# A change to a kernel

A Trainium2 kernel in Tile for eight cores. Each change is traced through the code before it is run; then its result is given, and at the end why.

## The inputs

From the reference program:

~~~python
kernel_name = 'mk_adaln_d1_jaxref_r8_db7c1e'
~~~

The reference program's inputs, by name, type and shape, before any split over the cores:

~~~text
L0_attn_x: bfloat16 [16, 256, 128]
L0_attn_Wqkv: bfloat16 [128, 384]
L0_attn_bqkv: bfloat16 [384]
L0_attn_Wln: bfloat16 [128, 128]
L0_attn_bln: bfloat16 [128]
L0_ffn_Wqkv: bfloat16 [6, 128, 3072]
L0_ffn_q_scale: bfloat16 [6, 64]
L0_ffn_k_scale: bfloat16 [6, 64]
L0_ffn_Wo: bfloat16 [6, 1024, 128]
L0_ffn_ln_g: bfloat16 [6, 128]
L0_ffn_ln_b: bfloat16 [6, 128]
L0_ffn_W1: bfloat16 [6, 128, 682]
L0_ffn_b1: bfloat16 [6, 682]
L0_ffn_W2: bfloat16 [6, 341, 128]
L0_ffn_b2: bfloat16 [6, 128]
L0_c: bfloat16 [16, 128]
L0_wmod: bfloat16 [128, 768]
~~~

## The kernel

This version passes the check below. Parts that the changes do not touch are left out, as marked.

~~~python
import math
import ml_dtypes
import numpy as np
import concourse.bass as bass
import concourse.tile as tile
from concourse import mybir
BF = mybir.dt.bfloat16
F32 = mybir.dt.float32
I32 = mybir.dt.int32
ACT = mybir.ActivationFunctionType
OP = mybir.AluOpType
AX = mybir.AxisListType
DEPTH = 6
# ... lines 14 to 19 left out
def _rot_tables():
    half = np.arange(0, 64, 2, dtype=np.float64)
    inv = 1.0 / 10000.0 ** (half / 64)
# ... lines 23 to 38 left out
def _consts():
# ... lines 40 to 45 left out
    one = np.ones((128, 1))
# ... lines 47 to 64 left out
def schedule(ops, slots, preopen=(), lag=0.0, stats=None, hold=0.0, beta=0.0):
# ... lines 66 to 72 left out
    for o in ops:
        for d in o["deps"]:
            users[d].append(o["i"])
# ... lines 76 to 86 left out
    while ready or pend:
        best = None
        for i, t in ready.items():
# ... lines 90 to 96 left out
            st = max(t, free_at[e], now)
            if e == "A" and o["table"] and table not in (None, o["table"]):
                st_ = st + SWITCH
            else:
                st_ = st
            key = (st_ + beta * prio[i], prio[i])
            if best is None or key < best[0]:
                best = (key, i, st, st_)
        nxt = min(pend)[0] if pend else None
        if best is None or (nxt is not None and nxt <= best[3]):
# ... lines 107 to 112 left out
            for u in users[i]:
                same = ops[u]["e"] == ops[i]["e"]
                arrive[u] = max(arrive[u], f + (SAME[ops[i]["e"]] if same else LAT) + (2000 if ops[i]["e"] == "S" else 0))
# ... lines 116 to 119 left out
        _, i, st, st_ = best
# ... lines 121 to 125 left out
        if e == "A" and o["table"]:
# ... lines 127 to 132 left out
        pend.append((f, i))
        order.append((st_, len(order), i))
# ... lines 135 to 137 left out
def kernel(tc, ins, outs):
    nc = tc.nc
    out = outs[0]
    V, A, G, T, S = nc.vector, nc.scalar, nc.gpsimd, nc.tensor, nc.sync
# ... lines 142 to 144 left out
    with ExitStack() as es:
        P = lambda name, bufs, **k: es.enter_context(tc.tile_pool(name=name, bufs=bufs, **k))
        one = P("one", 1)
        wts = P("wts", 2)
        dbl = P("dbl", 2)
        sml = P("sml", 4)
        psW = P("psW", 3, space=bass.MemoryType.PSUM)
        psN = P("psN", 2, space=bass.MemoryType.PSUM)
        def wide(shape):
            return psW.tile(shape, F32, name="wide", tag="wide")
        def pa(shape, dt=F32):
            return psN.tile(shape, dt, name="nar", tag="nar")
        def pt(shape, dt=BF):
            return pa(shape, dt)
        fr_cm = tc.tile_pool(name="front", bufs=1)
        fr = fr_cm.__enter__()
        cst = one.tile([128, cst_d.shape[1]], BF, name="cst")
        S.dma_start(out=cst[:], in_=cst_d[:, :])
        I = cst[:, 0:128]
        NI = cst[:, 128:256]
        CEN = cst[:, 256:384]
        SEL = cst[:, 384:386]
        MEAN = cst[:, 386:387]
        ONE = cst[:, 387:388]
# ... lines 169 to 173 left out
        xt = fr.tile([128, 2, 2, 128], BF, name="xt")
        S.dma_start(out=xt[:], in_=x_in[:, :, :].rearrange("b (p t) f -> p b t f", t=2))
        rowsa = fr.tile([128, 128], BF, name="rowsa")
        V.memset(rowsa[:], 0.0)
        rows = fr.tile([128, 128], BF, name="rows")
# ... lines 179 to 181 left out
        def addrow(key, src, n, w=128, col=0, new=True, eng=None):
# ... lines 183 to 185 left out
            (eng or S).dma_start(out=rows[r0[key] : r0[key] + n, col : col + w], in_=src)
        wmod = fr.tile([128, 768], BF, name="wmod")
        wa = fr.tile([128, 384], BF, name="wa")
        bqk = fr.tile([1, 384], BF, name="bqk")
        wln = fr.tile([128, 128], BF, name="wln")
        A.dma_start(out=rowsa[0:2, :], in_=ins["L0_c"][:, :])
        A.dma_start(out=wmod[:], in_=ins["L0_wmod"][:, :])
        S.dma_start(out=wa[:], in_=ins["L0_attn_Wqkv"][:, :])
        S.dma_start(out=bqk[:], in_=ins["L0_attn_bqkv"][:].unsqueeze(0))
        A.dma_start(out=rowsa[2:5, :], in_=ins["L0_attn_bqkv"][:].rearrange("(a b) -> a b", a=3))
        A.dma_start(out=rowsa[5:6, :], in_=ins["L0_attn_bln"][:].unsqueeze(0))
        S.dma_start(out=wln[:], in_=ins["L0_attn_Wln"][:, :])
        def load_w(l):
            wq = wts.tile([128, 3072], BF, name="wq", tag="wq")
            S.dma_start(out=wq[:], in_=ins["L0_ffn_Wqkv"][l])
            wo = wts.tile([128, 8, 128], BF, name="wo", tag="wo")
            S.dma_start(out=wo[:], in_=ins["L0_ffn_Wo"][l].rearrange("(p r) c -> r p c", r=128))
            w1 = wts.tile([128, 2 * DI], BF, name="w1", tag="w1")
            S.dma_start(out=w1[:], in_=ins["L0_ffn_W1"][l])
            w2 = wts.tile([128, 3, 128], BF, name="w2", tag="w2")
            G.memset(w2[0:1, 2, :], 0.0)
            S.dma_start(out=w2[0:114, 0:2, :], in_=ins["L0_ffn_W2"][l, 0:228].rearrange("(c r) d -> r c d", r=114))
            S.dma_start(out=w2[1:114, 2, :], in_=ins["L0_ffn_W2"][l, 228:341])
# ... lines 209 to 216 left out
            for c, (o, n) in enumerate(CH):
                addrow("b1%d%d" % (half, c), ins["L0_ffn_b1"][:, half * DI + o : half * DI + o + n], DEPTH, n)
        W = {0: load_w(0)}
        rot = one.tile([128, 160, 128], BF, name="rot")
        for i in range(5):
            S.dma_start(out=rot[:, 32 * i : 32 * i + 32, :], in_=rot_d[:, 4096 * i : 4096 * i + 4096].rearrange("p (s c) -> p s c", c=128))
        def rsqrt_steps(ss, n, res, tag):
            d = {}
            def seed0():
                d["y"] = sml.tile([128, n], I32, name="yi", tag="yi" + tag)
                V.tensor_scalar(d["y"][:], ss().bitcast(I32), 1, None, op0=OP.logical_shift_right)
            def seed1():
                V.tensor_scalar(d["y"][:], d["y"][:], -1, 0x5F3759DF, op0=OP.mult, op1=OP.add)
                d["y"] = d["y"][:].bitcast(F32)
            def square():
                d["t"] = sml.tile([128, n], F32, name="t0", tag="t0" + tag)
                V.tensor_tensor(d["t"][:], d["y"], d["y"], op=OP.mult)
            def times():
                V.tensor_tensor(d["t"][:], d["t"][:], ss(), op=OP.mult)
            def poly():
                V.scalar_tensor_tensor(d["t"][:], d["t"][:], -10.0 / 3.0, d["t"][:], op0=OP.add, op1=OP.mult)
            def last():
                V.scalar_tensor_tensor(res(), d["t"][:], 5.0, d["y"], op0=OP.add, op1=OP.mult)
            return [seed0, seed1, square, times, poly, last]
# ... lines 241 to 246 stand in the diff
        V.tensor_copy(pva[:], pa_ps[:, 0:6])
# ... lines 248 to 253 stand in the diff
        V.tensor_copy(s_hi[:], silu[:])
        s_lo = fr.tile([128, 2], BF, name="s_lo")
        V.tensor_tensor(s_lo[:], silu[:], s_hi[:], op=OP.subtract)
        mod_ps = pa([128, 12])
        for j in range(6):
            T.matmul(mod_ps[:, 2 * j : 2 * j + 2], lhsT=wmod[:, 128 * j : 128 * j + 128], rhs=s_hi[:], start=True, stop=False)
            T.matmul(mod_ps[:, 2 * j : 2 * j + 2], lhsT=wmod[:, 128 * j : 128 * j + 128], rhs=s_lo[:], start=False, stop=True)
        mod = one.tile([128, 6, 2], F32, name="mod")
        V.tensor_copy(mod[:].rearrange("p a b -> p (a b)"), mod_ps[:])
        sc1 = one.tile([128, 2, 2], F32, name="sc1")
        for i, j in enumerate((1, 4)):
            V.tensor_scalar(sc1[:, i, :], mod[:, j, :], 1.0, None, op0=OP.add)
        gat = one.tile([128, 2, 2], F32, name="gat")
        sgn = fr.tile([128, 2, 2], F32, name="sgn")
        for i, j in enumerate((2, 5)):
            V.tensor_scalar(sgn[:, i, :], mod[:, j, :], 0.0, 2.0, op0=OP.is_ge, op1=OP.mult)
            V.tensor_scalar(sgn[:, i, :], sgn[:, i, :], -1.0, None, op0=OP.add)
            V.tensor_tensor(gat[:, i, :], mod[:, j, :], sgn[:, i, :], op=OP.mult)
            V.scalar_tensor_tensor(gat[:, i, :], gat[:, i, :], 0.25, sgn[:, i, :], op0=OP.max, op1=OP.mult)
        wm = sml.tile([128, 2], F32, name="wm")
        V.tensor_reduce(wm[:], wa[:, 0:256].rearrange("p (a b) -> p a b", b=128), axis=AX.X, op=OP.add)
        V.tensor_scalar(wm[:], wm[:], 1.0 / 128, None, op0=OP.mult)
        wc = fr.tile([128, 256], BF, name="wc")
        bm = sml.tile([1, 2], F32, name="bm")
        V.tensor_reduce(bm[:, 1:2], bqk[:, 128:256], axis=AX.X, op=OP.add)
        V.tensor_scalar(bm[:, 1:2], bm[:, 1:2], 1.0 / 128, None, op0=OP.mult)
        bc = fr.tile([1, 384], BF, name="bc")
        V.tensor_copy(bc[:, 256:384], bqk[:, 256:384])
        for i in range(2):
            V.tensor_scalar(wc[:, 128 * i : 128 * i + 128], wa[:, 128 * i : 128 * i + 128], wm[:, i : i + 1], None, op0=OP.subtract)
# ... lines 284 to 309 stand in the diff
        V.tensor_scalar(gb[:], gat[:, 0, :], BLN, None, op0=OP.mult)
        perm = lambda t, b: t[:, 256 * b : 256 * b + 256].rearrange("p (c t) -> p t c", t=2)
        for b in range(2):
# ... lines 313 to 403 stand in the diff
        V.tensor_scalar(qsg[:], qsg[:], -1.0, None, op0=OP.add)
        qsc = one.tile([128, 2 * DEPTH], F32, name="qsc")
        V.tensor_tensor(qsc[:], qk_col, qsg[:], op=OP.mult)
        V.scalar_tensor_tensor(qsc[:], qsc[:], 1e-8, qsg[:], op0=OP.max, op1=OP.mult)
        qin = one.tile([128, 2 * DEPTH], F32, name="qin")
        V.tensor_tensor(qin[:], qsc[:], qsc[:], op=OP.mult)
        V.reciprocal(qin[:], qin[:])
        V.tensor_scalar(qin[:], qin[:], 64.0 / 9.0, None, op0=OP.mult)
        gain = one.tile([128, DEPTH], F32, name="gain")
        V.tensor_scalar(gain[:], pv[:, r0["g"] : r0["g"] + DEPTH], 0.375, None, op0=OP.mult)
        sc2 = one.tile([128, 2], F32, name="sc2")
# ... lines 415 to 421 stand in the diff
        vbd = [one.tile([128, 4, 2, 2, 512], BF, name="vbd%d" % b) for b in range(2)]
        khx = one.tile([128, 16, 4, 96], BF, name="khx")
        G.memset(khx[:, :, 0, 0:32], 0.0)
        for b in range(2):
            G.memset(xs[0][b][64:128, 0:1], 0.0)
            G.memset(xb1[b][:, 0:1], 0.0)
            for i in range(2):
                G.memset(vbd[b][64 * i : 64 * i + 64, :, :, 1 - i, :], 0.0)
                G.memset(vbd[b][64 * i : 64 * i + 32, 0, 0, i, :], 0.0)
        def evac(eng, dst, src):
            if eng == "A":
# ... lines 433 to 461 stand in the diff
        def op(eng, ns, fn, r=(), w=(), take=(), give=(), table=None, b=0, kind=None):
            i = len(ops)
            deps = set()
            for k in r:
                deps.update(last_w.get(k, ()))
            for k in w:
                deps.update(readers.get(k, ()))
                deps.update(last_w.get(k, ()))
            for k in r:
                readers.setdefault(k, []).append(i)
            for k in w:
                if readers.get(k):
                    last_w[k] = [i]
                    readers[k] = []
                else:
                    last_w.setdefault(k, []).append(i)
            ops.append(dict(kind=kind, bonus=BONUS.get(kind, 0.0), e=eng, ns=ns, fn=fn, deps=deps, take=take, give=give, table=table, b=b, i=i))
        def pick(kind, default, cost):
            e = CHOICE.get(kind, default)
            return e, cost[e]
        D = {}
        SLOTS = dict(wide=3, nar=2, sq=4, pr=2, pT=2, o=2, ln=2, w=2)
        def act(n, ap=0):
            return 60 + 0.833 * n + 93 * ap
# ... lines 486 to 489 left out
        def project(l, b):
            B = "%d.%d." % (l, b)
            xa = xs[0][b]
            chain = []
            for r, role in enumerate("kq"):
# ... lines 495 to 497 left out
                for hf in range(2):
                    K = B + role + str(hf)
                    hs = slice(4 * hf, 4 * hf + 4)
                    def f1(K=K, wof=wof, hf=hf):
                        ps = D[K] = wide([128, 4, 256])
# ... lines 503 to 505 left out
                    eR, nR = pick("raw%s%d%d" % (role, hf, b), "A", {"A": act(1024, 1), "V": dve(1024)})
                    def f2(K=K, hs=hs, ci=ci, raw=raw, eR=eR):
                        if eR == "A":
                            A.activation(raw[:, hs, :], D[K][:], ACT.Copy, scale=qsc[:, ci : ci + 1])
                        else:
                            V.tensor_scalar(raw[:, hs, :], D[K][:], qsc[:, ci : ci + 1], None, op0=OP.mult)
                    eng, nS = pick("sq%s%d%d" % (role, hf, b), "V", {"V": 600, "G": 2060})
                    def f3(K=K, hs=hs, raw=raw, eng=eng):
                        sq = D[K + "sq"] = tl(sqp, [128, 4, 256], BF, "sq")
                        (G if eng == "G" else V).tensor_tensor(sq[:], raw[:, hs, :], raw[:, hs, :], op=OP.mult)
                    op("T", 4 * 131, f1, [("xs0", b), ("w", l)], [K + "ps"], take=[("wide", K)], b=b, kind="proj%s%d%d" % (role, hf, b))
                    op(eR, nR, f2, [K + "ps"], [("raw", role, hf, b)], give=[("wide", K)], b=b, kind="raw%s%d%d" % (role, hf, b))
                    op(eng, nS, f3, [("raw", role, hf, b)] + chain, [K + "sq"], take=[("sq", K)], b=b, kind="sq%s%d%d" % (role, hf, b))
                    chain = [K + "sq"]
                def f4(ci=ci, B=B, role=role):
                    ss_ps = D[B + "ss" + role] = pa([128, 2, 16])
                    for p in range(8):
                        sq = D[B + role + str(p // 4) + "sq"]
                        for t in range(2):
                            T.matmul(ss_ps[:, t, 2 * p : 2 * p + 2], lhsT=sq[:, p % 4, 128 * t : 128 * t + 128], rhs=sel2[:, ci, :], start=True, stop=True)
                Ks = [B + role + str(hf) for hf in range(2)]
                op("T", 16 * 30, f4, [K + "sq" for K in Ks], [B + "ss" + role], take=[("nar", B + "ss" + role)], give=[("sq", K) for K in Ks], b=b, kind="ss%s%d" % (role, b))
                norm(l, b, role)
            for gg in range(2):
                K = B + "v" + str(gg)
                def f1(K=K, gg=gg):
                    ps = D[K] = wide([128, 2, 512])
# ... lines 533 to 541 left out
                eV, nV = pick("v%d%d" % (gg, b), "A", {"A": act(1024), "V": dve(1024)})
                def f2(K=K, gg=gg, eV=eV):
                    evac(eV, vs[b][:, 2 * gg : 2 * gg + 2], D[K][:])
                op("T", 600, f1, [("xs0", b), ("w", l)], [K + "ps"], take=[("wide", K)], b=b, kind="projv%d%d" % (gg, b))
                op(eV, nV, f2, [K + "ps"], [("v", b, gg)], give=[("wide", K)], b=b, kind="v%d%d" % (gg, b))
            def f3():
                for e in range(2):
                    r = 64 * e
                    S.dma_start(out=vbd[b][r : r + 64, :, 1, e, :], in_=vs[b][r : r + 64])
                    S.dma_start(out=vbd[b][r : r + 32, 1:4, 0, e, :], in_=vs[b][r + 32 : r + 64, 0:3])
                    S.dma_start(out=vbd[b][r + 32 : r + 64, :, 0, e, :], in_=vs[b][r : r + 32])
            op("S", 2500, f3, [("v", b, 0), ("v", b, 1)], [("vbd", b)], b=b)
        def norm(l, b, role):
# ... lines 555 to 558 left out
            def f1():
                ss = D[B + "sss" + role] = sml.tile([128, 32], F32, name="ss", tag="ss")
                V.tensor_scalar(ss[:], D[B + "ss" + role][:].rearrange("p a b -> p (a b)"), 64.0 / 9.0 * 1e-24, None, op0=OP.max)
            op("V", 105, f1, [B + "ss" + role], [Kr + "0"], give=[("nar", B + "ss" + role)], b=b, kind="rs%s%d" % (role, b))
            steps = rsqrt_steps(lambda: D[B + "sss" + role][:], 32, lambda: rn[:].rearrange("p a b -> p (a b)"), "n%d" % b)
            for n, f in enumerate(steps):
                op("V", 105, f, [Kr + str(n)], [Kr + str(n + 1)] + ([("rn", role, b)] if n == 5 else []), b=b, kind="rs%s%d" % (role, b))
            for hf in range(2):
                K = B + "tb" + role + str(hf)
                hs = slice(4 * hf, 4 * hf + 4)
                def f2(K=K, hf=hf):
                    tb = D[K] = pt([128, 4, 256])
                    for p in range(4):
                        for t in range(2):
                            for e in range(2):
                                h = 8 * hf + 2 * p + e
                                T.transpose(tb[64 * e : 64 * e + 64, p, 128 * t : 128 * t + 128], rn[:, t, h : h + 1].broadcast_to([128, 64]), I)
# ... lines 576 to 579 left out
        def rotate(l):
            B = "%d." % l
            for role, tab, s0, chunks in (("k", 32, -32, 6), ("q", 96, 0, 4)):
                src = rawj[role][:].rearrange("p a (g s) -> p (a g) s", s=64)
                src3 = rawj[role][:].rearrange("p a (b u s) -> p (a b) u s", b=2, s=64)
                dep = [("hat", role, hf, b) for hf in range(2) for b in range(2)]
                for c in range(chunks):
                    K = B + "rot" + role + str(c)
                    ext = role == "k" and c < 2
                    n = 48 if ext else 64
                    eng, nE = pick("rev%s%d" % (role, c), "VA"[c % 2], {"A": act(16 * n), "V": dve(16 * n)})
                    def f1(K=K, c=c, src=src, src3=src3, tab=tab, s0=s0, ext=ext):
                        ps = D[K] = wide([128, 16, 64])
                        for s in range(16):
# ... lines 594 to 596 left out
                            else:
                                T.matmul(ps[:, s, :], lhsT=rot[:, tab + pos, :], rhs=src[:, :, pos], start=True, stop=True)
                    def f2(K=K, c=c, role=role, ext=ext, eng=eng):
                        ps = D[K]
                        cs = slice(16 * c, 16 * c + 16)
# ... lines 602 to 607 left out
                    op("T", 16 * 33, f1, dep, [K], take=[("wide", K)], b=2, kind="rot%s%d" % (role, c))
                    op(eng, nE, f2, [K], [("r", role)], give=[("wide", K)], b=2, kind="rev%s%d" % (role, c))
        def attend(l, b, t):
# ... lines 611 to 613 left out
            def f1():
                s_ps = D[B + "s"] = wide([128, 2, 8, 64])
                for p in range(8):
                    for e in range(2):
                        pr = slice(64 * e, 64 * e + 64)
# ... lines 619 to 627 left out
                for e in range(2):
                    pr = slice(64 * e, 64 * e + 64)
                    T.matmul(s_ps[:, e], lhsT=PICK[t][pr], rhs=MASK[pr].unsqueeze(1).broadcast_to([64, 8, 64]), start=False, stop=True)
            def f2():
                mx = D[B + "mx"] = sml.tile([128, 2, 8], BF, name="mx", tag="mx")
                V.tensor_reduce(mx[:].rearrange("p a b -> p (a b)"), D[B + "s"][:].rearrange("p a b k -> p (a b) k"), axis=AX.X, op=OP.max)
            def f3():
                for e in range(2):
                    T.matmul(D[B + "s"][:, e], lhsT=NI, rhs=D[B + "mx"][:, e].unsqueeze(2).broadcast_to([128, 8, 64]), start=False, stop=True, skip_group_check=True)
            def f4():
                pr_sb = D[B + "pr"] = tl(dbl, [128, 8, 128], BF, "pr_sb")
                A.activation(pr_sb[:].rearrange("p a (e k) -> p e a k", e=2), D[B + "s"][:], ACT.Exp)
            def f5():
                p_T = D[B + "p_T"] = pt([128, 8, 128])
                for c in range(8):
                    T.transpose(p_T[:, c, :], D[B + "pr"][:, c, :], I)
            U = "%d%d" % (t, b)
            eP, nP = pick("pT" + U, "V", {"A": act(1024), "V": dve(1024, 0.52)})
            eO, nO = pick("oT" + U, "A", {"A": act(1024), "V": dve(1024, 0.52)})
            def f6():
                pT = D[B + "pT"] = tl(dbl, [128, 8, 128], BF, "pT")
                evac(eP, pT[:], D[B + "p_T"][:])
            def f7():
                den = D[B + "den"] = pa([128, 16])
                for p in range(8):
                    T.matmul(den[:, 2 * p : 2 * p + 2], lhsT=D[B + "pT"][:, p, :], rhs=SEL, start=True, stop=True)
            def f8():
                rd = D[B + "rd"] = sml.tile([128, 16], F32, name="rd", tag="rd")
                V.reciprocal(rd[:], D[B + "den"][:])
            def f9():
                o_ps = D[B + "o"] = wide([128, 8, 2, 64])
                pT = D[B + "pT"]
                for p in range(8):
                    for j in range(4):
                        jr = slice(32 * j, 32 * j + 32)
                        T.matmul(
                            o_ps[jr, p],
# ... lines 665 to 669 left out
            def f10():
                o_sb = D[B + "osb"] = tl(dbl, [128, 16, 64], BF, "o_sb")
                V.tensor_tensor(o_sb[:], D[B + "o"][:].rearrange("p i h d -> p (i h) d"), D[B + "rd"][:].unsqueeze(2).broadcast_to([128, 16, 64]), op=OP.mult)
            def f11():
                o_T = D[B + "o_T"] = pt([128, 8, 128])
                for c in range(8):
                    T.transpose(o_T[:, c, :], D[B + "osb"][:, 2 * c : 2 * c + 2, :].rearrange("p a b -> p (a b)"), I)
            def f12():
                evac(eO, oTs[b][:, :, 128 * t : 128 * t + 128], D[B + "o_T"][:])
            op("T", 790, f1, [("r", "k"), ("r", "q")], [B + "s"], take=[("wide", B + "s")], b=b, kind="S" + U)
            op("V", dve(1024), f2, [B + "s"], [B + "mx"], b=b, kind="mx" + U)
            op("T", 530, f3, [B + "mx"], [B + "s2"], b=b, kind="ni" + U)
            op("A", act(1024), f4, [B + "s2"], [B + "pr"], take=[("pr", B)], give=[("wide", B + "s")], table="exp", b=b, kind="exp" + U)
# ... lines 683 to 686 left out
            op("T", 720, f9, [B + "pT", B + "den", ("vbd", b)], [B + "o"], take=[("wide", B + "o")], give=[("pT", B)], b=b, kind="av" + U)
            op("V", dve(1024), f10, [B + "o", B + "rd"], [B + "osb"], take=[("o", B)], give=[("wide", B + "o")], b=b, kind="o" + U)
            op("T", 530, f11, [B + "osb"], [B + "o_T"], take=[("nar", B + "o_T")], give=[("o", B)], b=b, kind="OT" + U)
            op(eO, nO, f12, [B + "o_T"], [("oT", b, t)], give=[("nar", B + "o_T")], b=b, kind="oT" + U)
        def shift_ops(i, b):
            def f1():
                A.copy(xs[i][b][0:64, :], xT[b][0:64, :])
            def f2():
                G.tensor_copy(xs[i][b][64:128, 1:256], xT[b][64:128, 0:255])
            op("A", act(256), f1, [("xT", b)], [("xs%d" % i, b)], b=b, kind="sh%d" % b)
            op("G", 340, f2, [("xT", b)], [("xs%d" % i, b)], b=b, kind="sh%d" % b)
        def ffn(l, b):
            B = "%d.%d." % (l, b)
            def f1():
                y_ps = D[B + "y"] = pa([128, 256])
                for p in range(8):
                    T.matmul(y_ps[:], lhsT=W[l][1][:, p, :], rhs=oTs[b][:, p, :], start=(p == 0), stop=(p == 7))
            def f2():
                V.tensor_tensor(xb1[b][:, 1:257], D[B + "y"][:], xT[b][:], op=OP.add)
            def f2b():
                V.tensor_tensor(xT[b][:], D[B + "y"][:], xT[b][:], op=OP.add)
            op("T", 8 * 131, f1, [("oT", b, 0), ("oT", b, 1), ("w", l)], [B + "y"], take=[("nar", B + "y")], b=b, kind="f1.%d" % b)
            op("V", dve(256), f2, [B + "y", ("xT", b)], [("xb1", b)], b=b, kind="f2.%d" % b)
            op("V", dve(256), f2b, [B + "y", ("xb1", b)], [("xT", b)], give=[("nar", B + "y")], b=b, kind="f3.%d" % b)
            def g1():
                c_ps = D[B + "c"] = pa([128, 256])
                T.matmul(c_ps[:], lhsT=CLO, rhs=xb1[b][:, 1:257], start=True, stop=False)
                T.matmul(c_ps[:], lhsT=CHI, rhs=xb1[b][:, 0:256], start=False, stop=True)
            def g2():
                sq = D[B + "lsq"] = tl(dbl, [128, 256], BF, "lsq")
                A.activation(sq[:], D[B + "c"][:], ACT.Square)
            def g3():
                xc = D[B + "lxc"] = tl(dbl, [128, 256], BF, "lxc")
                V.tensor_copy(xc[:], D[B + "c"][:])
            def g4():
                v_ps = D[B + "lv"] = pa([128, 2])
                for t in range(2):
                    T.matmul(v_ps[:, t : t + 1], lhsT=D[B + "lsq"][:, 128 * t : 128 * t + 128], rhs=MEAN, start=True, stop=True)
            def g5():
                var = D[B + "lvar"] = sml.tile([128, 2], F32, name="lvar", tag="lvar")
                V.tensor_scalar(var[:], D[B + "lv"][:], 1e-5, None, op0=OP.add)
            def lrs():
                rs = D[B + "rs"] = sml.tile([128, 2], BF, name="lrs", tag="lrs")
                return rs[:]
            def g6():
                rb = D[B + "rb"] = pt([128, 256])
                for t in range(2):
                    T.transpose(rb[:, 128 * t : 128 * t + 128], D[B + "rs"][:, t : t + 1].broadcast_to([128, 128]), I)
            def g7():
                xg = D[B + "xg"] = tl(dbl, [128, 256], BF, "xg")
                V.tensor_tensor(xg[:], D[B + "rb"][:], D[B + "lxc"][:], op=OP.mult)
                V.tensor_scalar(xg[:], xg[:], gain[:, l : l + 1], vec("b", l), op0=OP.mult, op1=OP.add)
            op("T", 262, g1, [("xb1", b)], [B + "c"], take=[("nar", B + "c")], b=b, kind="f4.%d" % b)
            op("A", act(256), g2, [B + "c"], [B + "lsq"], take=[("ln", B)], b=b, kind="f5.%d" % b)
            op("V", dve(256), g3, [B + "c", B + "lsq"], [B + "lxc"], give=[("nar", B + "c")], b=b, kind="f6.%d" % b)
            op("T", 60, g4, [B + "lsq"], [B + "lv"], take=[("nar", B + "lv")], b=b, kind="f7.%d" % b)
            op("V", 75, g5, [B + "lv"], [B + "l0"], give=[("nar", B + "lv")], b=b, kind="f8.%d" % b)
            for n, f in enumerate(rsqrt_steps(lambda: D[B + "lvar"][:], 2, lrs, "l%d" % b)):
                op("V", 75, f, [B + "l%d" % n], [B + "l%d" % (n + 1)] + ([B + "rs"] if n == 5 else []), b=b, kind="f9.%d" % b)
            op("T", 110, g6, [B + "rs"], [B + "rb"], take=[("nar", B + "rb")], b=b, kind="f10.%d" % b)
            op("V", 600, g7, [B + "rb", B + "lxc"], [B + "xg"], give=[("nar", B + "rb")], b=b, kind="f11.%d" % b)
            for h in (1, 0):
                for c, (o, n) in enumerate(CH):
                    def f3(h=h, c=c, o=o, n=n):
                        if not c:
                            D[B + "h%d" % h] = wide([128, 3, 256])
                        T.matmul(D[B + "h%d" % h][0:n, c, :], lhsT=W[l][2][:, h * DI + o : h * DI + o + n], rhs=D[B + "xg"][:], start=True, stop=True)
                    op("T", 131, f3, [B + "xg", ("w", l)], [B + "h%d%d" % (h, c), B + "ho%d" % h], take=[] if c else [("wide", B + "h%d" % h)], b=b, kind="f12.%d" % b)
            for c, (o, n) in enumerate(CH):
                def f4(c=c, n=n):
                    if not c:
                        D[B + "gl"] = tl(dbl, [128, 3, 256], BF, "gl")
                    A.activation(D[B + "gl"][0:n, c], D[B + "h1"][0:n, c], ACT.Gelu, bias=vec("b11%d" % c, l)[0:n])
                def f5(c=c, n=n):
                    if not c:
                        D[B + "uu"] = tl(dbl, [128, 3, 256], BF, "uu")
                    V.scalar_tensor_tensor(D[B + "uu"][0:n, c], D[B + "h0"][0:n, c], vec("b10%d" % c, l)[0:n], D[B + "gl"][0:n, c], op0=OP.add, op1=OP.mult)
                def f6(c=c):
                    if not c:
                        D[B + "y2"] = pa([128, 256])
                    T.matmul(D[B + "y2"][:], lhsT=W[l][3][0:114, c, :], rhs=D[B + "uu"][0:114, c, :], start=(c == 0), stop=(c == 2))
                last = c == 2
                op("A", act(256, 1), f4, [B + "h1%d" % c], [B + "gl%d" % c, B + "glo"], give=[("wide", B + "h1")] if last else [], table="gelu", b=b, kind="f13.%d" % b)
                op("V", 400, f5, [B + "h0%d" % c, B + "gl%d" % c], [B + "uu%d" % c, B + "uuo"], give=[("wide", B + "h0")] if last else [], b=b, kind="f14.%d" % b)
                op("T", 131, f6, [B + "uu%d" % c, ("w", l)], [B + "y2"], take=[] if c else [("nar", B + "y2")], give=[("ln", B)] if last else [], b=b, kind="f15.%d" % b)
            def f7():
                V.scalar_tensor_tensor(xT[b][:], D[B + "y2"][:], vec("b2", l), xT[b][:], op0=OP.add, op1=OP.add)
            op("V", dve(256) + 60, f7, [B + "y2"], [("xT", b)], give=[("nar", B + "y2")], b=b, kind="f16.%d" % b)
            if l + 1 < DEPTH:
                shift_ops(0, b)
        def load_op(l):
            def f():
                W[l] = load_w(l)
            op("S", 3500, f, [], [("w", l)], take=[("w", l)], b=-1)
        def free_w(l):
            op("-", 0, lambda: None, [("xT", 0), ("xT", 1)], [], give=[("w", l)], b=-1)
        rawj = {r: mn.tile([128, 8, 512], BF, name="raw" + r) for r in "kq"}
        raws = {r: [rawj[r][:, :, 256 * b : 256 * b + 256] for b in range(2)] for r in "kq"}
        qh = mn.tile([128, 64, 64], BF, name="qh")
# ... lines 786 to 795 stand in the diff
            for b in range(2):
                project(l, b)
            rotate(l)
            for t in range(2):
                for b in range(2):
                    attend(l, b, t)
            for b in range(2):
                ffn(l, b)
            free_w(l)
        order = schedule(ops, dict(SLOTS, w=2), preopen=[("w", 0)])
# ... lines 806 to 823 stand in the diff
~~~

## The check

Each version is built for the chip and then run in the instruction-level simulator with its race detector on. The run must end, and the outputs must be finite and agree with the reference within bounds. A version can fail by a data race, a semaphore race, a deadlock, NaN or inf, wrong values, a read of memory that it has not written, or a refusal by the build. The simulator fills memory that was never written with NaN and refuses most reads of bytes that still belong to an earlier tile. Tile gives a tile its slot at its first write; tiles of one tag take their slots in the order in which the code first writes them, while other ready work may be reordered; a deadlock over slots is found when the kernel is built.

## Change 1, to the kernel above

~~~diff
--- before.py
+++ after.py
@@ -241,6 +241,16 @@
         def rsqrt(ss, n, res, tag):
             for f in rsqrt_steps(lambda: ss, n, lambda: res, tag):
                 f()
+        st = sml.tile([128, 4, 6], F32, name="st")
+        mv = sml.tile([128, 4, 2], F32, name="mv")
+        for i in range(4):
+            V.bn_stats(st[:, i, :], xt[:, i // 2, i % 2, :])
+        for i in range(4):
+            V.bn_aggr(mv[:, i, :], st[:, i, :])
+        var = sml.tile([128, 4], F32, name="var")
+        V.tensor_scalar(var[:], mv[:, :, 1], 1e-5, None, op0=OP.add)
+        rstd = sml.tile([128, 4], F32, name="rstd")
+        rsqrt(var[:], 4, rstd[:], "s")
         pa_ps = pt([128, 128])
         T.transpose(pa_ps[:], rowsa[:], I)
         pva = one.tile([128, 6], F32, name="pva")
@@ -248,6 +258,14 @@
         bq_b = fr.tile([128, 1], BF, name="bq_b")
         V.tensor_copy(bq_b[:], pa_ps[:, 2:3])
         BV, BLN = pva[:, 4:5], pva[:, 5:6]
+        xn = fr.tile([128, 4, 128], BF, name="xn")
+        xT_ps = pt([128, 4, 128])
+        hT_ps = pt([128, 4, 128])
+        for i in range(4):
+            T.transpose(xT_ps[:, i, :], xt[:, i // 2, i % 2, :], I)
+        for i in range(4):
+            V.tensor_scalar(xn[:, i, :], xt[:, i // 2, i % 2, :], mv[:, i, 0:1], rstd[:, i : i + 1], op0=OP.subtract, op1=OP.mult)
+            T.transpose(hT_ps[:, i, :], xn[:, i, :], I)
         silu = fr.tile([128, 2], F32, name="silu")
         A.activation(silu[:], pva[:, 0:2], ACT.Silu)
         s_hi = fr.tile([128, 2], BF, name="s_hi")
@@ -284,26 +302,8 @@
         V.tensor_scalar(bc[:, 128:256], bqk[:, 128:256], bm[:, 1:2], None, op0=OP.subtract)
         ones_row = fr.tile([1, 128], BF, name="ones_row")
         V.memset(ones_row[:], 1.0)
-        st = sml.tile([128, 4, 6], F32, name="st")
-        mv = sml.tile([128, 4, 2], F32, name="mv")
-        for i in range(4):
-            V.bn_stats(st[:, i, :], xt[:, i // 2, i % 2, :])
-        for i in range(4):
-            V.bn_aggr(mv[:, i, :], st[:, i, :])
-        var = sml.tile([128, 4], F32, name="var")
-        V.tensor_scalar(var[:], mv[:, :, 1], 1e-5, None, op0=OP.add)
-        rstd = sml.tile([128, 4], F32, name="rstd")
-        rsqrt(var[:], 4, rstd[:], "s")
         sca = sml.tile([128, 2], F32, name="sca")
         V.tensor_scalar(sca[:], sc1[:, 0, :], 0.375, None, op0=OP.mult)
-        xn = fr.tile([128, 4, 128], BF, name="xn")
-        xT_ps = pt([128, 4, 128])
-        hT_ps = pt([128, 4, 128])
-        for i in range(4):
-            T.transpose(xT_ps[:, i, :], xt[:, i // 2, i % 2, :], I)
-        for i in range(4):
-            V.tensor_scalar(xn[:, i, :], xt[:, i // 2, i % 2, :], mv[:, i, 0:1], rstd[:, i : i + 1], op0=OP.subtract, op1=OP.mult)
-            T.transpose(hT_ps[:, i, :], xn[:, i, :], I)
         x0T = fr.tile([128, 512], F32, name="x0T")
         hT = fr.tile([128, 512], BF, name="hT")
         gb = sml.tile([128, 2], F32, name="gb")
@@ -313,91 +313,12 @@
             V.tensor_scalar(perm(hT, b), hT_ps[:, 2 * b : 2 * b + 2, :], sca[:, b : b + 1], mod[:, 0, b : b + 1], op0=OP.mult, op1=OP.add)
         for b in range(2):
             A.activation(perm(x0T, b), xT_ps[:, 2 * b : 2 * b + 2, :], ACT.Identity, bias=gb[:, b : b + 1])
-        tok = lambda i: hT[:, 256 * (i // 2) + (i % 2) * 128 : 256 * (i // 2) + (i % 2) * 128 + 128]
-        q_ps = pa([128, 512])
-        T.matmul(q_ps[:], lhsT=wc[:, 0:128], rhs=hT[:], start=True, stop=True)
-        bc_ps = pa([128, 1])
-        T.matmul(bc_ps[:], lhsT=CEN, rhs=bq_b[:], start=True, stop=True)
-        bqc = sml.tile([128, 1], F32, name="bqc")
-        V.tensor_copy(bqc[:], bc_ps[:])
-        kv_in = wide([128, 4, 256])
-        for i in range(4):
-            T.matmul(kv_in[:, i, 0:128], lhsT=tok(i), rhs=wc[:, 128:256], start=True, stop=False)
-            T.matmul(kv_in[:, i, 128:256], lhsT=tok(i), rhs=wa[:, 256:384], start=False, stop=False)
-            T.matmul(kv_in[:, i, :], lhsT=ones_row[:], rhs=bc[:, 128:384], start=False, stop=True)
-        k2 = fr.tile([128, 4, 128], F32, name="k2")
-        s1 = sml.tile([128, 4], F32, name="s1")
-        for i in range(4):
-            A.activation(k2[:, i, :], kv_in[:, i, 0:128], ACT.Square, accum_out=s1[:, i : i + 1])
-        vv = fr.tile([128, 4, 128], BF, name="vv")
-        V.tensor_copy(vv[:], kv_in[:, :, 128:256])
-        q2T = fr.tile([128, 512], BF, name="q2T")
-        A.activation(q2T[:], q_ps[:], ACT.Square, bias=bqc[:])
-        inv = sml.tile([128, 4], F32, name="inv")
-        V.tensor_scalar(inv[:], s1[:], 1e-7, None, op0=OP.add)
-        V.reciprocal(inv[:], inv[:])
-        k2n = fr.tile([128, 4, 128], BF, name="k2n")
-        k2q = fr.tile([128, 4, 128], BF, name="k2q")
-        for b in range(2):
-            bs = slice(2 * b, 2 * b + 2)
-            V.tensor_tensor(k2n[:, bs, :], k2[:, bs, :], inv[:, bs].unsqueeze(2).broadcast_to([128, 2, 128]), op=OP.mult)
-        V.tensor_tensor(k2q[:], k2n[:], k2n[:], op=OP.mult)
-        kv_ps = wide([128, 2, 132])
-        for b in range(2):
-            for i in range(2):
-                T.matmul(kv_ps[:, b, 128:129], lhsT=k2q[:, 2 * b + i, :], rhs=ONE, start=(i == 0), stop=(i == 1))
-            for i in range(2):
-                T.matmul(kv_ps[:, b, 0:128], lhsT=k2n[:, 2 * b + i, :], rhs=vv[:, 2 * b + i, :], start=(i == 0), stop=(i == 1))
-        kss = sml.tile([128, 2], F32, name="kss")
-        V.tensor_scalar(kss[:], kv_ps[:, :, 128], 1e-24, None, op0=OP.max)
-        krn = sml.tile([128, 2], F32, name="krn")
-        rsqrt(kss[:], 2, krn[:], "k")
-        kvs = fr.tile([128, 2, 128], BF, name="kvs")
-        for b in range(2):
-            V.tensor_scalar(kvs[:, b, :], kv_ps[:, b, 0:128], krn[:, b : b + 1], 0.375 / 16, op0=OP.mult, op1=OP.mult)
-        q4T = fr.tile([128, 512], BF, name="q4T")
-        V.tensor_tensor(q4T[:], q2T[:], q2T[:], op=OP.mult)
-        qs_ps = pa([128, 2, 4])
-        for i in range(4):
-            T.matmul(qs_ps[:, 0, i : i + 1], lhsT=q2T[:, 128 * i : 128 * i + 128], rhs=ONE, start=True, stop=True)
-            T.matmul(qs_ps[:, 1, i : i + 1], lhsT=q4T[:, 128 * i : 128 * i + 128], rhs=ONE, start=True, stop=True)
-        qi = sml.tile([128, 4], F32, name="qi")
-        V.tensor_scalar(qi[:], qs_ps[:, 0, :], 1e-7, None, op0=OP.add)
-        V.reciprocal(qi[:], qi[:])
-        n2 = sml.tile([128, 4], F32, name="n2")
-        V.tensor_tensor(n2[:], qs_ps[:, 1, :], qi[:], op=OP.mult)
-        V.tensor_tensor(n2[:], n2[:], qi[:], op=OP.mult)
-        V.tensor_scalar(n2[:], n2[:], 1e-24, None, op0=OP.max)
-        rq = sml.tile([128, 4], F32, name="rq")
-        rsqrt(n2[:], 4, rq[:], "q")
-        V.scalar_tensor_tensor(rq[:], rq[:], 0.375, qi[:], op0=OP.mult, op1=OP.mult)
-        t2_ps = pa([128, 4, 128])
-        for i in range(4):
-            T.matmul(t2_ps[:, i, :], lhsT=q2T[:, 128 * i : 128 * i + 128], rhs=kvs[:, i // 2, :], start=True, stop=True)
-        u = fr.tile([128, 4, 128], BF, name="u")
-        uT_ps = pt([128, 4, 128])
-        for i in range(4):
-            V.scalar_tensor_tensor(u[:, i, :], t2_ps[:, i, :], rq[:, i : i + 1], vv[:, i, :], op0=OP.mult, op1=OP.add)
-            T.transpose(uT_ps[:, i, :], u[:, i, :], I)
-        uT = fr.tile([128, 512], BF, name="uT")
-        x1T = one.tile([128, 512], F32, name="x1T")
-        xb = one.tile([128, 512], BF, name="xb")
-        for b in range(2):
-            sl = slice(256 * b, 256 * b + 256)
-            V.tensor_copy(uT[:, sl], uT_ps[:, 2 * b : 2 * b + 2, :].rearrange("p a b -> p (a b)"))
-            o_ps = pa([128, 256])
-            T.matmul(o_ps[:], lhsT=wln[:], rhs=uT[:, sl], start=True, stop=True)
-            V.scalar_tensor_tensor(xb[:, sl], o_ps[:], gat[:, 0, b : b + 1], x0T[:, sl], op0=OP.mult, op1=OP.add)
-            V.scalar_tensor_tensor(x1T[:, sl], o_ps[:], gat[:, 0, b : b + 1], x0T[:, sl], op0=OP.mult, op1=OP.add)
         pv_ps = pt([128, 128])
         T.transpose(pv_ps[:], rows[:], I)
         pv = one.tile([128, 128], F32, name="pv")
         V.tensor_copy(pv[:], pv_ps[:])
         def vec(key, i=0):
             return pv[:, r0[key] + i : r0[key] + i + 1]
-        fr_cm.__exit__(None, None, None)
-        mn = P("main", 1)
-        sqp = P("sqp", 4)
         qk_col = pv[:, r0["qs"] : r0["qs"] + 2 * DEPTH]
         qsg = one.tile([128, 2 * DEPTH], F32, name="qsg")
         V.tensor_scalar(qsg[:], qk_col, 0.0, 2.0, op0=OP.is_ge, op1=OP.mult)
@@ -415,7 +336,86 @@
         V.tensor_scalar(sc2[:], sc1[:, 1, :], 0.375, None, op0=OP.mult)
         sel2 = one.tile([128, 2 * DEPTH, 2], BF, name="sel2")
         for i in range(2 * DEPTH):
-            V.tensor_scalar(sel2[:, i, :], SEL, qin[:, i : i + 1], None, op0=OP.mult)
+            G.tensor_scalar(sel2[:, i, :], SEL, qin[:, i : i + 1], None, op0=OP.mult)
+        tok = lambda i: hT[:, 256 * (i // 2) + (i % 2) * 128 : 256 * (i // 2) + (i % 2) * 128 + 128]
+        q_ps = pa([128, 512])
+        T.matmul(q_ps[:], lhsT=wc[:, 0:128], rhs=hT[:], start=True, stop=True)
+        bc_ps = pa([128, 1])
+        T.matmul(bc_ps[:], lhsT=CEN, rhs=bq_b[:], start=True, stop=True)
+        bqc = sml.tile([128, 1], F32, name="bqc")
+        V.tensor_copy(bqc[:], bc_ps[:])
+        kv_in = wide([128, 4, 256])
+        for i in range(4):
+            T.matmul(kv_in[:, i, 0:128], lhsT=tok(i), rhs=wc[:, 128:256], start=True, stop=False)
+            T.matmul(kv_in[:, i, 128:256], lhsT=tok(i), rhs=wa[:, 256:384], start=False, stop=False)
+            T.matmul(kv_in[:, i, :], lhsT=ones_row[:], rhs=bc[:, 128:384], start=False, stop=True)
+        k2 = fr.tile([128, 4, 128], F32, name="k2")
+        s1 = sml.tile([128, 4], F32, name="s1")
+        for i in range(4):
+            A.activation(k2[:, i, :], kv_in[:, i, 0:128], ACT.Square, accum_out=s1[:, i : i + 1])
+        vv = fr.tile([128, 4, 128], BF, name="vv")
+        V.tensor_copy(vv[:], kv_in[:, :, 128:256])
+        q2T = fr.tile([128, 512], BF, name="q2T")
+        A.activation(q2T[:], q_ps[:], ACT.Square, bias=bqc[:])
+        inv = sml.tile([128, 4], F32, name="inv")
+        V.tensor_scalar(inv[:], s1[:], 1e-7, None, op0=OP.add)
+        V.reciprocal(inv[:], inv[:])
+        k2n = fr.tile([128, 4, 128], BF, name="k2n")
+        k2q = fr.tile([128, 4, 128], BF, name="k2q")
+        for b in range(2):
+            bs = slice(2 * b, 2 * b + 2)
+            V.tensor_tensor(k2n[:, bs, :], k2[:, bs, :], inv[:, bs].unsqueeze(2).broadcast_to([128, 2, 128]), op=OP.mult)
+        V.tensor_tensor(k2q[:], k2n[:], k2n[:], op=OP.mult)
+        kv_ps = wide([128, 2, 132])
+        for b in range(2):
+            for i in range(2):
+                T.matmul(kv_ps[:, b, 128:129], lhsT=k2q[:, 2 * b + i, :], rhs=ONE, start=(i == 0), stop=(i == 1))
+            for i in range(2):
+                T.matmul(kv_ps[:, b, 0:128], lhsT=k2n[:, 2 * b + i, :], rhs=vv[:, 2 * b + i, :], start=(i == 0), stop=(i == 1))
+        kss = sml.tile([128, 2], F32, name="kss")
+        V.tensor_scalar(kss[:], kv_ps[:, :, 128], 1e-24, None, op0=OP.max)
+        krn = sml.tile([128, 2], F32, name="krn")
+        rsqrt(kss[:], 2, krn[:], "k")
+        kvs = fr.tile([128, 2, 128], BF, name="kvs")
+        for b in range(2):
+            V.tensor_scalar(kvs[:, b, :], kv_ps[:, b, 0:128], krn[:, b : b + 1], 0.375 / 16, op0=OP.mult, op1=OP.mult)
+        q4T = fr.tile([128, 512], BF, name="q4T")
+        V.tensor_tensor(q4T[:], q2T[:], q2T[:], op=OP.mult)
+        qs_ps = pa([128, 2, 4])
+        for i in range(4):
+            T.matmul(qs_ps[:, 0, i : i + 1], lhsT=q2T[:, 128 * i : 128 * i + 128], rhs=ONE, start=True, stop=True)
+            T.matmul(qs_ps[:, 1, i : i + 1], lhsT=q4T[:, 128 * i : 128 * i + 128], rhs=ONE, start=True, stop=True)
+        qi = sml.tile([128, 4], F32, name="qi")
+        V.tensor_scalar(qi[:], qs_ps[:, 0, :], 1e-7, None, op0=OP.add)
+        V.reciprocal(qi[:], qi[:])
+        n2 = sml.tile([128, 4], F32, name="n2")
+        V.tensor_tensor(n2[:], qs_ps[:, 1, :], qi[:], op=OP.mult)
+        V.tensor_tensor(n2[:], n2[:], qi[:], op=OP.mult)
+        V.tensor_scalar(n2[:], n2[:], 1e-24, None, op0=OP.max)
+        rq = sml.tile([128, 4], F32, name="rq")
+        rsqrt(n2[:], 4, rq[:], "q")
+        V.scalar_tensor_tensor(rq[:], rq[:], 0.375, qi[:], op0=OP.mult, op1=OP.mult)
+        t2_ps = pa([128, 4, 128])
+        for i in range(4):
+            T.matmul(t2_ps[:, i, :], lhsT=q2T[:, 128 * i : 128 * i + 128], rhs=kvs[:, i // 2, :], start=True, stop=True)
+        u = fr.tile([128, 4, 128], BF, name="u")
+        uT_ps = pt([128, 4, 128])
+        for i in range(4):
+            V.scalar_tensor_tensor(u[:, i, :], t2_ps[:, i, :], rq[:, i : i + 1], vv[:, i, :], op0=OP.mult, op1=OP.add)
+            T.transpose(uT_ps[:, i, :], u[:, i, :], I)
+        uT = fr.tile([128, 512], BF, name="uT")
+        x1T = one.tile([128, 512], F32, name="x1T")
+        xb = one.tile([128, 512], BF, name="xb")
+        for b in range(2):
+            sl = slice(256 * b, 256 * b + 256)
+            V.tensor_copy(uT[:, sl], uT_ps[:, 2 * b : 2 * b + 2, :].rearrange("p a b -> p (a b)"))
+            o_ps = pa([128, 256])
+            T.matmul(o_ps[:], lhsT=wln[:], rhs=uT[:, sl], start=True, stop=True)
+            V.scalar_tensor_tensor(xb[:, sl], o_ps[:], gat[:, 0, b : b + 1], x0T[:, sl], op0=OP.mult, op1=OP.add)
+            V.scalar_tensor_tensor(x1T[:, sl], o_ps[:], gat[:, 0, b : b + 1], x0T[:, sl], op0=OP.mult, op1=OP.add)
+        fr_cm.__exit__(None, None, None)
+        mn = P("main", 1)
+        sqp = P("sqp", 4)
         xT = [one.tile([128, 256], F32, name="xT%d" % b) for b in range(2)]
         xs = [[one.tile([128, 256], BF, name="xs%d" % b) for b in range(2)]]
         xb1 = [one.tile([128, 257], BF, name="xb1%d" % b) for b in range(2)]
@@ -433,29 +433,6 @@
                 A.copy(dst, src)
             else:
                 V.tensor_copy(dst, src)
-        def write_shift(i, b):
-            A.copy(xs[i][b][0:64, :], xT[b][0:64, :])
-            G.tensor_copy(xs[i][b][64:128, 1:256], xT[b][64:128, 0:255])
-        def layernorm(src):
-            c_ps = pa([128, 256])
-            T.matmul(c_ps[:], lhsT=CEN, rhs=src, start=True, stop=True)
-            sq = dbl.tile([128, 256], BF, name="lsq", tag="lsq")
-            A.activation(sq[:], c_ps[:], ACT.Square)
-            xc = dbl.tile([128, 256], BF, name="lxc", tag="lxc")
-            V.tensor_copy(xc[:], c_ps[:])
-            v_ps = pa([128, 2])
-            for t in range(2):
-                T.matmul(v_ps[:, t : t + 1], lhsT=sq[:, 128 * t : 128 * t + 128], rhs=MEAN, start=True, stop=True)
-            vv_ = sml.tile([128, 2], F32, name="lvar", tag="lvar")
-            V.tensor_scalar(vv_[:], v_ps[:], 1e-5, None, op0=OP.add)
-            rs = sml.tile([128, 2], BF, name="lrs", tag="lrs")
-            rsqrt(vv_[:], 2, rs[:], "l")
-            rb = pt([128, 256])
-            for t in range(2):
-                T.transpose(rb[:, 128 * t : 128 * t + 128], rs[:, t : t + 1].broadcast_to([128, 128]), I)
-            res = dbl.tile([128, 256], BF, name="lxn", tag="lxn")
-            V.tensor_tensor(res[:], rb[:], xc[:], op=OP.mult)
-            return res
         ops = []
         last_w, readers = {}, {}
         DMA_LAT = 2000
@@ -786,10 +763,29 @@
         rns = {r: [one.tile([128, 2, 16], BF, name="rn%s%d" % (r, b)) for b in range(2)] for r in "kq"}
         vs = [mn.tile([128, 4, 512], BF, name="vs%d" % b) for b in range(2)]
         oTs = [mn.tile([128, 8, 256], BF, name="oT%d" % b) for b in range(2)]
-        for b in range(2):
-            h = layernorm(xb[:, 256 * b : 256 * b + 256])
-            V.tensor_scalar(xT[b][:], h[:], sc2[:, b : b + 1], mod[:, 3, b : b + 1], op0=OP.mult, op1=OP.add)
-            write_shift(0, b)
+        c_ps = pa([128, 512])
+        for b in range(2):
+            T.matmul(c_ps[:, 256 * b : 256 * b + 256], lhsT=CEN, rhs=xb[:, 256 * b : 256 * b + 256], start=True, stop=True)
+        lsq2 = mn.tile([128, 512], BF, name="lsq2")
+        A.activation(lsq2[:], c_ps[:], ACT.Square)
+        lxc2 = mn.tile([128, 512], BF, name="lxc2")
+        V.tensor_copy(lxc2[:], c_ps[:])
+        v_ps = pa([128, 4])
+        for i in range(4):
+            T.matmul(v_ps[:, i : i + 1], lhsT=lsq2[:, 128 * i : 128 * i + 128], rhs=MEAN, start=True, stop=True)
+        var2 = sml.tile([128, 4], F32, name="var2")
+        V.tensor_scalar(var2[:], v_ps[:], 1e-5, None, op0=OP.add)
+        rs2 = sml.tile([128, 4], BF, name="rs2")
+        rsqrt(var2[:], 4, rs2[:], "s")
+        rb = pt([128, 512])
+        for i in range(4):
+            T.transpose(rb[:, 128 * i : 128 * i + 128], rs2[:, i : i + 1].broadcast_to([128, 128]), I)
+        for b in range(2):
+            sl = slice(256 * b, 256 * b + 256)
+            V.tensor_tensor(lxc2[:, sl], rb[:, sl], lxc2[:, sl], op=OP.mult)
+            V.tensor_scalar(xs[0][b][0:64, :], lxc2[0:64, sl], sc2[0:64, b : b + 1], mod[0:64, 3, b : b + 1], op0=OP.mult, op1=OP.add)
+            V.tensor_scalar(xs[0][b][64:128, 1:256], lxc2[64:128, 256 * b : 256 * b + 255], sc2[64:128, b : b + 1], mod[64:128, 3, b : b + 1], op0=OP.mult, op1=OP.add)
+            A.activation(xT[b][:], lxc2[:, sl], ACT.Identity, scale=sc2[:, b : b + 1], bias=mod[:, 3, b : b + 1])
         for l in range(DEPTH):
             if l:
                 load_op(l)
@@ -806,18 +802,21 @@
         with tc.manual_schedule():
             for i in order:
                 ops[i]["fn"]()
-        oo = one.tile([128, 512], BF, name="oo")
-        f_ps = pt([128, 4, 128])
-        for b in range(2):
-            sl = slice(256 * b, 256 * b + 256)
-            V.scalar_tensor_tensor(oo[:, sl], xT[b][:], gat[:, 1, b : b + 1], x1T[:, sl], op0=OP.mult, op1=OP.add)
-        for i in range(4):
-            T.transpose(f_ps[:, i, :], oo[:].rearrange("p (c t) -> p t c", t=4)[:, i, :], I)
-        mine = one.tile([128, 512], BF, name="mine")
-        V.tensor_copy(mine[:], f_ps[:].rearrange("p a b -> p (a b)"))
-        every = one.tile([128, 8, 512], BF, name="every")
-        with tc.collective(replica_groups=[list(range(8))], shared_outs=[every[:]], sems=1) as cc:
-            (recv,) = cc.sems
-            cc.remote_dma_broadcast_einops(every[:], mine[:], remote_sem=recv, repeat="R p f -> S p R f")
-            cc.wait_inc(recv, 16, acquire=[every[:]])
-        S.dma_start(out=out[:, :, :].rearrange("b n f -> (b n f)").rearrange("(r p f) -> p r f", r=8, p=128), in_=every[:])
+        every = [one.tile([128, 8, 256], BF, name="every%d" % b) for b in range(2)]
+        with tc.collective(replica_groups=[list(range(8))], shared_outs=[every[0][:], every[1][:]], sems=2) as cc:
+            mine = []
+            for b in range(2):
+                sl = slice(256 * b, 256 * b + 256)
+                oo = one.tile([128, 256], BF, name="oo%d" % b)
+                V.scalar_tensor_tensor(oo[:], xT[b][:], gat[:, 1, b : b + 1], x1T[:, sl], op0=OP.mult, op1=OP.add)
+                f_ps = pt([128, 2, 128])
+                for i in range(2):
+                    T.transpose(f_ps[:, i, :], oo[:].rearrange("p (c t) -> p t c", t=2)[:, i, :], I)
+                m = one.tile([128, 256], BF, name="mine%d" % b)
+                V.tensor_copy(m[:], f_ps[:].rearrange("p a b -> p (a b)"))
+                mine.append(m)
+                cc.remote_dma_broadcast_einops(every[b][:], m[:], remote_sem=cc.sems[b], repeat="R p f -> S p R f")
+            for b in range(2):
+                cc.wait_inc(cc.sems[b], 16, acquire=[every[b][:]])
+        for b in range(2):
+            S.dma_start(out=out[:, :, :].rearrange("(r b) n f -> b r (n f)", b=2)[b].rearrange("r (p f) -> p r f", p=128), in_=every[b][:])
~~~

### Trace

1. Hunks in order.
 - Hunk 1: `st`, `mv`, `var`, `rstd` (pool `sml`, SBUF) move up, ahead of `pa_ps`; `rsqrt(..., "s")` goes with them.
 - Hunk 2: `xn`, `xT_ps`, `hT_ps` and their eight transposes move up, ahead of `silu` and `mod_ps`. Both PSUM tiles use tag `nar`.
 - Hunk 3: the old copies of those lines go; `sca` stays.
 - Hunk 4: the attention block leaves; `pv_ps` (`nar`) and the `pv`-derived columns come first.
 - Hunk 5: `sel2` goes from V to G, then the attention block stands again, followed by `fr_cm.__exit__`, `mn`, `sqp`.
 - Hunk 6: `write_shift` and `layernorm` go.
 - Hunk 7: one joint layernorm over 512 columns: `c_ps`, `v_ps`, `rb` (`nar`), `lsq2`, `lxc2` in `mn`, and direct writes to `xs` and `xT`.
 - Hunk 8: the final exchange is split per batch, with two semaphores and `every[0]`, `every[1]`.

2. Hunk 1: are the inputs written before they are read? `V.bn_stats(st[:, i, :], xt[:, i // 2, i % 2, :])` reads `xt`, filled by `S.dma_start(out=xt[:], ...)` earlier. `rsqrt` is defined just above. `var[:]` is 4 wide and the step tiles are `[128, 4]`. `rstd` is written by step `last`, before `xn` reads it. Nothing here needs `mod`, so the move has its operands.

3. Hunk 2, slots. `pt` calls `pa`, which gives `psN.tile(shape, dt, name="nar", tag="nar")`, and `psN = P("psN", 2, ...)`. Two slots exist, one bank each. `wide` has three slots of up to 4 KiB, so six banks; 6 + 2 = 8, the whole of PSUM, and the pool cannot hold a third narrow tile. The first writes of tag `nar` in the new code order are:
 - `pa_ps` by `T.transpose(pa_ps[:], rowsa[:], I)`,
 - `xT_ps` by `T.transpose(xT_ps[:, i, :], ...)`, i = 0 to 3,
 - `hT_ps` by `T.transpose(hT_ps[:, i, :], xn[:, i, :], I)`, i = 0 to 3,
 - `mod_ps` by `T.matmul(mod_ps[:, 2 * j : 2 * j + 2], ...)`, j = 0 to 5.

4. Running that by hand. `pa_ps` takes slot 0. `xT_ps` takes slot 1. `hT_ps` needs `pa_ps` released: its readers are `V.tensor_copy(pva[:], pa_ps[:, 0:6])` and `V.tensor_copy(bq_b[:], pa_ps[:, 2:3])`, which depend only on the `rowsa` transpose. Slot 0 frees and `hT_ps` takes it. Now `mod_ps` needs slot 0 or 1, so `xT_ps` or `hT_ps` must be released first.

5. Can `xT_ps` be released before `mod_ps` is written? Its only readers are `A.activation(perm(x0T, b), xT_ps[:, 2 * b : 2 * b + 2, :], ACT.Identity, bias=gb[:, b : b + 1])` for b = 0, 1. `gb` is written by `V.tensor_scalar(gb[:], gat[:, 0, :], BLN, None, op0=OP.mult)`. `gat` is computed from `mod[:, j, :]` and `sgn`, and `sgn` too is from `mod`. `mod` is written by `V.tensor_copy(mod[:]..., mod_ps[:])`. So the reader of slot 1 depends on `mod_ps`.

6. Can `hT_ps` be released instead? Its readers are `V.tensor_scalar(perm(hT, b), hT_ps[...], sca[:, b : b + 1], mod[:, 0, b : b + 1], ...)`. `sca` is from `sc1`, which is from `mod`; the other scalar is `mod` itself. Slot 0 depends on `mod_ps` as well. Both holders wait for `mod`, and `mod` waits for a slot that only those holders can give back.

7. Could reordering rescue it, with `mod_ps` written before `hT_ps`? Tiles of one tag get their first writes in the code's order, and `mod_ps`'s first matmul stands below both transpose loops. The `mod_ps` inputs are free: `s_hi` and `s_lo` come from `silu`, from `pva`, so they are ready, but they cannot open the slot early. In the old order `mod_ps` came before `xT_ps`, its one reader `V.tensor_copy(mod...)` ran without `xT_ps`, and only then did the two tiles fill the pool. The cycle is new and holds on every schedule.

8. Hunks 4 and 5, other slots. `pv_ps` comes after the reads of `hT_ps` and `xT_ps`, so it would open normally. `q_ps` and `bc_ps` hold two slots; `bc_ps` ends at `bqc`, and `q_ps` at `q2T`, whose bias is `bqc`; `qs_ps` then has room. `t2_ps` and `uT_ps` are together, each read by lines needing no third tile before `o_ps`: `t2_ps` ends with the `u` loop. `o_ps` takes that slot. No cycle.

9. `G.tensor_scalar(sel2[:, i, :], SEL, qin[:, i : i + 1], ...)`: output, `SEL` (a slice of `cst`) and `qin` are all SBUF. The Trainium skill's PSUM page bars GpSimd from PSUM only; no PSUM operand is here. `qin` is finished by V above it, and Tile adds that wait.

10. Hunk 7. `c_ps` is 512 fp32, 2 KiB, one bank; the two matmuls write disjoint columns and neither accumulates later. `rb` is read with `lxc2`, one PSUM input. `xs[0][b][64:128, 1:256]` is 255 columns from `lxc2[64:128, 256b : 256b+255]`; column 0 has the earlier `G.memset`. `xT[b]` is written whole by A. `rsqrt` tag `s` again has width 4. Names are all defined.

11. Hunk 8. `oo` viewed `(c t)` with t = 2 gives token 2c + t at partition c, row `(t, f)` of 256 elements; `m` is 128 × 256, and the output view `(p f)` with p = 128 matches that order. Each `every[b]` has its own semaphore and a wait before the store. The collective's inner code is not printed; nothing printed contradicts it.

12. Weighing: the slot cycle over tag `nar` among `xT_ps`, `hT_ps` and `mod_ps` is certain and comes at the front of the kernel, before anything else found. The forecast is a deadlock over slots, reported when the kernel is built.

Verdict before the run: it deadlocks (chance of passing: 3 in 100).

### Result

The version deadlocked.

~~~text
concourse.bass_interp.DeadlockException: Deadlock detected!
Tile nar_211 (needed by I-212, InstMatmult from kernel.py::277) is waiting for a slot of tag 'nar' (without tag= or offset=, a tile's tag is its name) of pool 'psN' (bufs=2); all of that tag's slots are held by nar_191, nar_192.
If the tiles on a line above must be live at the same time, raise bufs= for their tag or give some of them another tag.
Core 0, ins I-213, InstMatmult from kernel.py::278 deadlocked waiting for instruction I-212, InstMatmult from kernel.py::277 to start in instruction I-213
Core 0, ins I-214, InstMatmult from kernel.py::277 deadlocked waiting for instruction I-213, InstMatmult from kernel.py::278 to start in instruction I-214
Core 0, ins I-215, InstMatmult from kernel.py::278 deadlocked waiting for instruction I-213, InstMatmult from kernel.py::278 to start in instruction I-215
Core 0, ins I-215, InstMatmult from kernel.py::278 deadlocked waiting for instruction I-214, InstMatmult from kernel.py::277 to start in instruction I-215
Core 0, ins I-216, InstMatmult from kernel.py::277 deadlocked waiting for instruction I-213, InstMatmult from kernel.py::278 to start in instruction I-216
Core 0, ins I-217, InstMatmult from kernel.py::278 deadlocked waiting for instruction I-213, InstMatmult from kernel.py::278 to start in instruction I-217
Core 0, ins I-218, InstMatmult from kernel.py::277 deadlocked waiting for instruction I-213, InstMatmult from kernels/tile_own_a
~~~

## Trying a fix

Steps 3 to 6 found this: nar_191 and nar_192 are `xT_ps` and `hT_ps`, and nar_211 is `mod_ps`, whose first matmul is I-212 at line 277. A repair must free one narrow slot; an idle `wide` slot does so and keeps both transposes early.

~~~diff
--- before.py
+++ after.py
@@ -260,5 +260,5 @@
         BV, BLN = pva[:, 4:5], pva[:, 5:6]
         xn = fr.tile([128, 4, 128], BF, name="xn")
-        xT_ps = pt([128, 4, 128])
+        xT_ps = psW.tile([128, 4, 128], BF, name="wide", tag="wide")
         hT_ps = pt([128, 4, 128])
         for i in range(4):
~~~

Narrow slots then serve `pa_ps`, `hT_ps` and `mod_ps`, the last after `pa_ps` is released. The 1 KiB bf16 tile fits a `wide` slot of 4 KiB, so PSUM stays at eight banks; `kv_in` and `kv_ps` take the other two. The later narrow tiles close no cycle. Left over are faults the build had hidden: values of the joint layernorm, and the split exchange. None shows in the printed lines. Chance of passing: 85 in 100.

The patched version passed the check.

The run confirms that one move cures the fault for the check; the patched version was not run on a chip. It adds no order between `mod_ps` and the transposes and keeps the change, at the price of one `wide` slot held until `x0T` is written. "A repair must free one narrow slot" is too strict: writing and copying out `mod_ps` above both transpose loops would also do. The other hunks passed together, so none is proven alone.

## Why change 1 failed

The rule that decides the case is that a tile waits for a slot of its tag until a holder's accesses are over, while first writes within the tag keep the code's order. It comes from Tile's slot allocation, and the run bears it out. Before the change, `mod_ps` was written and copied into `mod` ahead of both transposed tiles, so their readers had their scalars without asking for another slot.

On a chip. The build stops while the instructions are being ordered, so no program exists and nothing reaches a chip.

The trace in hindsight. The forecast was right, by the real cause: steps 3 to 7 hold and decide the case. Recounted: two `nar` slots, twelve `mod_ps` matmuls, two readers of each holder.

Step 3's six `wide` banks rest on tiles such as `wide([128, 4, 256])`, 4 KiB each, times three. Those three slots also had room for `xT_ps`, which is what the patched version uses.

The patched version's pass bears out steps 8 to 11 as far as the check goes; step 11 rested on collective code that is not printed.

To carry over. When tiles that share a tag, in PSUM or in SBUF, change their place in the code, list that tag's first writes in code order. Wherever all slots are held, check that every access of some holder can run without the next tile in line or any tile behind it.
